# A change to a kernel

A Trainium2 kernel in Tile for eight cores. Each change is traced through the code before it is run; then its result is given, and at the end why.

## The inputs

From the reference program:

~~~python
kernel_name = 'mk_xattn_seq_d1_seqx_r4_28c815'
~~~

The reference program's inputs, by name, type and shape, before any split over the cores:

~~~text
x: bfloat16 [128, 128, 256]
ctx_1024: bfloat16 [128, 128, 256]
L0_xattn_Wq: bfloat16 [256, 256]
L0_xattn_bq: bfloat16 [256]
L0_xattn_Wk: bfloat16 [256, 256]
L0_xattn_bk: bfloat16 [256]
L0_xattn_Wv: bfloat16 [256, 256]
L0_xattn_bv: bfloat16 [256]
L0_xattn_Wo: bfloat16 [256, 256]
L0_xattn_bo: bfloat16 [256]
L0_xattn_ln1_g: bfloat16 [256]
L0_xattn_ln1_b: bfloat16 [256]
L0_xattn_W1: bfloat16 [256, 1024]
L0_xattn_b1: bfloat16 [1024]
L0_xattn_W2: bfloat16 [1024, 256]
L0_xattn_b2: bfloat16 [256]
L0_xattn_ln2_g: bfloat16 [256]
L0_xattn_ln2_b: bfloat16 [256]
~~~

## The kernel

This version passes the check below.

~~~python
import numpy as np
import concourse.bass as bass
import concourse.tile as tile
from concourse import mybir
from concourse.libnrt import CoreAddress, get_dma_mask_from_physical, logical_to_physical_core_id
from concourse.masks import make_identity
F32 = mybir.dt.float32
BF = mybir.dt.bfloat16
I32 = mybir.dt.int32
ACT = mybir.ActivationFunctionType
OP = mybir.AluOpType
ET = mybir.EngineType
EPS = 1e-5
SHIFT = -12.0
P_ = "L0_xattn_"
NB = 16
PBLK = [(0, 2), (2, 2), (4, 4), (8, 4), (12, 4)]
FBLK = [(0, 2), (2, 2), (4, 2), (6, 2), (8, 2), (10, 2), (12, 2), (14, 1), (15, 1)]
CHUNKS = [(0, 2), (2, 2), (4, 2), (6, 2), (8, 2), (10, 2), (12, 2), (14, 1), (15, 1)]
def input_shard_spec():
    ax = ("core_a", "core_b", "hbm")
    return {"x": (ax, None, None), "ctx_1024": (ax, None, None)}
def _peer(arm, rank):
    base = arm.logical - arm.logical % 8
    return CoreAddress.from_physical(logical_to_physical_core_id(base + rank, arm.node_id_4)), \
        logical_to_physical_core_id(base + rank, arm.node_id_4)
LOADS = dict(c0=3.6, wk=3.9, x0=4.4, wq=4.8, prow=4.9, wv=5.2, c1=5.6, x1=6.0, wo=6.4, bob=6.6, c2=7.4, x2=8.2, w1=9.8,
             w2=11.4, c3=12.6, x3=13.4, c4=14.2, x4=15.0)
class _Slot:
    def __init__(self, pool):
        self.pool, self.idx, self.users, self.tile = pool, None, [], None
    @property
    def tag(self):
        return f"{self.pool}{self.idx}"
class _Task:
    def __init__(self, name, eng, prio, fn, deps, slots):
        self.name, self.eng, self.prio, self.fn = name, eng, prio, fn
        self.deps = [d for d in deps if d is not None]
        self.slots = slots
        self.start = self.end = None
        self.on = None
class _Graph:
    LAT = 0.16
    SELF = {"pe": 0.0, "act": 0.14, "dve": 0.13, "pool": 0.11}
    WAIT = 0.04
    def __init__(self, pools):
        self.tasks, self.free = [], {p: [0.0] * n for p, n in pools.items()}
    def slot(self, pool):
        return _Slot(pool)
    def add(self, name, eng, prio, fn, deps=(), slots=()):
        t = _Task(name, eng, prio, fn, list(deps), list(slots))
        for s in t.slots:
            s.users.append(t)
        self.tasks.append(t)
        return t
    def at(self, time):
        t = _Task("load", {}, 0, None, [], [])
        t.start = t.end = time
        t.on = "dma"
        return t
    def run(self, cold=11.0):
        busy = {"pe": 0.0, "act": 0.0, "dve": 0.0, "pool": 0.0}
        todo, order = list(self.tasks), []
        while todo:
            best = {}
            for t in todo:
                if any(d.end is None for d in t.deps):
                    continue
                ready, ok = 0.0, True
                for s in t.slots:
                    if s.idx is None:
                        m = min(self.free[s.pool])
                        if m == float("inf"):
                            ok = False
                            break
                        ready = max(ready, m)
                if not ok:
                    continue
                for e in t.eng:
                    r = ready
                    for d in t.deps:
                        r = max(r, d.end + (self.SELF[e] if d.on == e else self.LAT))
                    r = max(r, busy[e])
                    key = (r + self.WAIT * t.prio, t.prio)
                    if e not in best or key < best[e][0]:
                        best[e] = (key, r, t)
            assert best, "schedule stuck"
            e = min(best, key=lambda q: best[q][1])
            _, r, t = best[e]
            dur = t.eng[e] * (1.7 if e == "pe" and r < cold else 1.0)
            t.start, t.end, t.on = r, r + dur, e
            busy[e] = t.end
            for s in t.slots:
                if s.idx is None:
                    f = self.free[s.pool]
                    s.idx = f.index(min(f))
                    f[s.idx] = float("inf")
                if all(u.end is not None for u in s.users):
                    self.free[s.pool][s.idx] = max(u.end for u in s.users) + self.LAT
            todo.remove(t)
            order.append(t)
        return order
def kernel(tc, ins, outs):
    nc = tc.nc
    out = outs[0]
    x, c = ins["x"], ins["ctx_1024"]
    W = {k: ins[P_ + k] for k in ("Wq", "bq", "Wk", "bk", "Wv", "bv", "Wo", "bo", "ln1_g", "ln1_b",
                                  "W1", "b1", "W2", "b2", "ln2_g", "ln2_b")}
    from contextlib import ExitStack
    with ExitStack() as st:
        cons = st.enter_context(tc.sbuf_pool(name="cons", bufs=1))
        wk = st.enter_context(tc.sbuf_pool(name="wk", bufs=1))
        ps = st.enter_context(tc.psum_pool(name="ps", bufs=1))
        wq = cons.tile([128, 2, 256], BF, name="wq")
        wkk = cons.tile([128, 2, 256], BF, name="wkk")
        wv = cons.tile([128, 2, 256], BF, name="wv")
        wo = cons.tile([128, 2, 256], BF, name="wo")
        w1 = cons.tile([128, 2, 1024], BF, name="w1")
        w2 = cons.tile([128, 8, 256], BF, name="w2")
        xs = [cons.tile([128, n, 256], BF, name=f"xs{i}") for i, (s, n) in enumerate(PBLK)]
        cs = [cons.tile([128, n, 256], BF, name=f"cs{i}") for i, (s, n) in enumerate(PBLK)]
        prow = cons.tile([16, 128], BF, name="prow")
        bob = cons.tile([128, 256], BF, name="bob")
        g2b = cons.tile([128, 256], BF, name="g2b")
        b2b = cons.tile([128, 256], BF, name="b2b")
        b2l = cons.tile([128, 256], BF, name="b2l")
        nc.vector.memset(b2l[:], 0.0)
        def ldc(i):
            s, n = PBLK[i]
            nc.sync.dma_start(out=cs[i][:], in_=c[s:s + n].rearrange("b s d -> s b d"))
        def ldx(i):
            s, n = PBLK[i]
            nc.sync.dma_start(out=xs[i][:], in_=x[s:s + n].rearrange("b s d -> s b d"))
        def ldw(t, n):
            nc.sync.dma_start(out=t[:], in_=W[n].rearrange("(t p) n -> p t n", p=128))
        ldc(0)
        ldw(wkk, "Wk")
        ldx(0)
        ldw(wq, "Wq")
        ldw(wv, "Wv")
        r = 0
        rows = {}
        for n, k in (("bq", 2), ("bv", 2), ("ln1_g", 2), ("ln1_b", 2), ("b1", 8)):
            nc.scalar.dma_start(out=prow[r:r + k, :], in_=W[n].rearrange("(t p) -> t p", p=128))
            rows[n] = r
            r += k
        ldc(1)
        ldx(1)
        ldw(wo, "Wo")
        nc.sync.dma_start(out=bob[:], in_=W["bo"].rearrange("(o n) -> o n", o=1).broadcast_to([128, 256]))
        ldc(2)
        ldx(2)
        ldw(w1, "W1")
        ldw(w2, "W2")
        nc.sync.dma_start(out=b2l[0:1, :], in_=W["ln1_b"].rearrange("(o n) -> o n", o=1))
        nc.sync.dma_start(out=b2l[1:2, :], in_=W["b2"].rearrange("(o n) -> o n", o=1))
        nc.sync.dma_start(out=g2b[:], in_=W["ln2_g"].rearrange("(o n) -> o n", o=1).broadcast_to([128, 256]))
        nc.sync.dma_start(out=b2b[:], in_=W["ln2_b"].rearrange("(o n) -> o n", o=1).broadcast_to([128, 256]))
        ldc(3)
        ldx(3)
        ldc(4)
        ldx(4)
        nc.scalar.preload_act_table_set("natural_log_exp_and_others")
        ident = cons.tile([128, 128], BF, name="ident")
        make_identity(nc, ident[:])
        pidx = cons.tile([128, 1], I32, name="pidx")
        nc.gpsimd.iota(pidx[:], pattern=[[0, 1]], base=0, channel_multiplier=1)
        pbit = cons.tile([128, 1], I32, name="pbit")
        nc.vector.tensor_scalar(pbit[:], pidx[:], 16, None, OP.bitwise_and, OP.bypass)
        me = cons.tile([128, 1], F32, name="me")
        mo = cons.tile([128, 1], F32, name="mo")
        nc.vector.tensor_scalar(me[:], pbit[:], 0, None, OP.is_equal, OP.bypass)
        nc.vector.tensor_scalar(mo[:], pbit[:], 0, None, OP.not_equal, OP.bypass)
        ones2 = cons.tile([128, 128], BF, name="ones2")
        nc.vector.memset(ones2[:], 0.0)
        nc.vector.memset(ones2[0:2, :], 1.0)
        onez = cons.tile([128, 128], BF, name="onez")
        nc.vector.memset(onez[:], 1.0)
        nc.vector.memset(onez[:, 0:1], 0.0)
        epst = cons.tile([128, 1], F32, name="epst")
        nc.vector.memset(epst[:], EPS)
        shift = cons.tile([128, 1], F32, name="shift")
        nc.vector.memset(shift[:], SHIFT)
        vx = cons.tile([128, NB, 16, 17], BF, name="vx")
        nc.gpsimd.memset(vx[:, :, :, 16:17], 1.0)
        rsum = cons.tile([128, NB, 16], F32, name="rsum")
        pc = cons.tile([128, 16], F32, name="pc")
        pcb = cons.tile([128, 16], BF, name="pcb")
        bq = pc[:, rows["bq"]:rows["bq"] + 2]
        bv = pc[:, rows["bv"]:rows["bv"] + 2]
        g1 = pc[:, rows["ln1_g"]:rows["ln1_g"] + 2]
        fb1r = pc[:, rows["b1"]:rows["b1"] + 8]
        fb1 = cons.tile([128, 8], F32, name="fb1")
        dg = cons.tile([128, 2, 128], BF, name="dg")
        bvl = cons.tile([128, 2, 128], BF, name="bvl")
        boz = cons.tile([128, 256], BF, name="boz")
        recv = [cons.tile([128, 7, n * 256], BF, name=f"recv{i}") for i, (s, n) in enumerate(CHUNKS)]
        ysend = [cons.tile([128, n, 256], BF, name=f"ysend{i}") for i, (s, n) in enumerate(CHUNKS)]
        chunk_of = {b: (i, b - s) for i, (s, n) in enumerate(CHUNKS) for b in range(s, s + n)}
        pblk_of = {b: (i, b - s) for i, (s, n) in enumerate(PBLK) for b in range(s, s + n)}
        fblk_of = {b: (i, b - s) for i, (s, n) in enumerate(FBLK) for b in range(s, s + n)}
        cc = st.enter_context(tc.collective(replica_groups=[list(range(8))],
                                            shared_outs=[t[:] for t in recv], sems=len(CHUNKS)))
        gr = _Graph({"mm": 4, "s": 2, "e": 6, "cT": 2, "xT": 2, "ke": 3, "ko": 3, "q": 3, "xb": 6, "cx": 3, "ct": 3,
                     "z": 3, "sm": 8, "xh": 3, "x1T": 8, "h": 2, "yh": 4})
        C = 1 / 1950.0
        def A_(n, ptr=0):
            return (n + 61) / 1200.0 + 0.094 * ptr
        def V_(n, ptr=0, x=1):
            return (n / x + 62) / 960.0 + 0.06 * ptr
        def mm(slot, shape, dt, name):
            slot.tile = ps.tile(shape, dt, name=name, tag=slot.tag)
            return slot.tile
        def sb(slot, shape, dt, name):
            if slot.tile is None:
                slot.tile = wk.tile(shape, dt, name=name, tag=slot.tag)
            return slot.tile
        def evac(eng, dst, src_):
            if eng == "act":
                nc.scalar.copy(dst, src_)
            else:
                nc.vector.tensor_copy(dst, src_)
        L = {n: gr.at(t) for n, t in LOADS.items()}
        m = gr.slot("mm")
        def f_pc(e, m=m):
            p = mm(m, [128, 32], BF, "pcp")
            nc.tensor.transpose(p[:, 0:16], prow[:], ident[0:16, 0:16])
        def f_pc2(e, m=m):
            nc.vector.tensor_copy(pc[:], m.tile[:, 0:16])
        def f_pc3(e, m=m):
            nc.vector.tensor_copy(pcb[:], m.tile[:, 0:16])
        t_pc = gr.add("pc", {"pe": 0.06}, -3.9, f_pc, [L["prow"]], [m])
        t_pc2 = gr.add("pc2", {"dve": 0.08}, -3.9, f_pc2, [t_pc], [m])
        t_pc3 = gr.add("pc3", {"dve": 0.08}, -0.9, f_pc3, [t_pc], [m])
        def f_bvl(e):
            for k in range(2):
                nc.vector.tensor_scalar(bvl[:, k, :], onez[:], bv[:, k:k + 1], None, OP.mult, OP.bypass)
        m = gr.slot("mm")
        def f_bo(e, m=m):
            p = mm(m, [128, 256], F32, "pbo")
            for k in range(2):
                nc.tensor.matmul(p[:], bvl[:, k, :], wo[:, k, :], start=k == 0, stop=k == 1)
        def f_bo2(e, m=m):
            nc.vector.tensor_tensor(boz[:], m.tile[:], bob[:], OP.add)
        t = gr.add("bvl", {"dve": 0.4}, -0.7, f_bvl, [t_pc2])
        t = gr.add("bo", {"pe": 512 * C}, -0.6, f_bo, [t, L["wo"]], [m])
        t_boz = gr.add("bo2", {"dve": V_(256)}, -0.5, f_bo2, [t, L["bob"]], [m])
        m = gr.slot("mm")
        def f_fb(e, m=m):
            p = mm(m, [128, 8], F32, "pb1")
            lb = rows["ln1_b"]
            for f in range(8):
                for k in range(2):
                    nc.tensor.matmul(p[:, f:f + 1], w1[:, k, f * 128:(f + 1) * 128], pcb[:, lb + k:lb + k + 1],
                                     start=k == 0, stop=k == 1)
        def f_fb2(e, m=m):
            nc.vector.tensor_tensor(fb1[:], m.tile[:], fb1r, OP.add)
        def f_dg(e):
            for k in range(2):
                nc.vector.tensor_scalar(dg[:, k, :], ident[:], g1[:, k:k + 1], None, OP.mult, OP.bypass)
        def f_w1(e, k):
            en = nc.vector if e == "dve" else nc.gpsimd
            en.tensor_scalar(w1[:, k, :], w1[:, k, :], g1[:, k:k + 1], None, OP.mult, OP.bypass)
        t = gr.add("fb", {"pe": 0.5}, 1.0, f_fb, [t_pc3, L["w1"]], [m])
        t_ffn = [gr.add("fb2", {"dve": 0.1}, 1.0, f_fb2, [t], [m]), gr.add("dg", {"dve": 0.4}, 1.1, f_dg, [t_pc2])]
        for k in range(2):
            t_ffn.append(gr.add("w1s", {"dve": 0.65}, 1.2, lambda e, k=k: f_w1(e, k), [t, t_pc2]))
        B = [dict() for _ in range(NB)]
        for i, (s0, n) in enumerate(PBLK):
            N = n * 128
            pr = s0 - 2.5
            S_ = {w: gr.slot(w) for w in ("cT", "xT", "ke", "ko", "q")}
            tr = {}
            for wi, (which, src_) in enumerate((("cT", cs[i]), ("xT", xs[i]))):
                for h in range(0, n, 2):
                    w = min(2, n - h)
                    m = gr.slot("mm")
                    def f1(e, m=m, src_=src_, h=h, w=w):
                        p = mm(m, [128, 2, 256], BF, "tp")
                        for j in range(w):
                            for k in range(2):
                                nc.tensor.transpose(p[:, k, j * 128:(j + 1) * 128],
                                                    src_[:, h + j, k * 128:(k + 1) * 128], ident[:])
                    def f2(e, m=m, sl=S_[which], h=h, w=w, which=which):
                        d = sb(sl, [128, 2, 512], BF, which)
                        evac(e, d[:, :, h * 128:(h + w) * 128], m.tile[:, :, 0:w * 128])
                    a = gr.add("tp", {"pe": 256 * w * C}, pr + wi * 0.05, f1, [L[f"{which[0]}{i}"]], [m])
                    tr.setdefault(which, []).append(
                        gr.add("tpe", {"dve": V_(256 * w, 0, 2), "act": A_(256 * w)}, pr + wi * 0.05, f2, [a],
                               [m, S_[which]]))
            kd, qd = [], []
            for t_ in range(2):
                m = gr.slot("mm")
                def f1(e, m=m, t_=t_, sl=S_["cT"], N=N):
                    p = mm(m, [128, 512], F32, "pk")
                    for k in range(2):
                        nc.tensor.matmul(p[:, 0:N], wkk[:, k, t_ * 128:(t_ + 1) * 128], sl.tile[:, k, 0:N],
                                         start=k == 0, stop=k == 1)
                a = gr.add("k", {"pe": 2 * N * C}, pr + 0.1, f1, tr["cT"] + [L["wk"]], [m, S_["cT"]])
                for nm, msk in (("ke", me), ("ko", mo)):
                    def f2(e, m=m, t_=t_, sl=S_[nm], N=N, nm=nm, msk=msk):
                        d = sb(sl, [128, 2, 512], BF, nm)
                        if e == "act":
                            nc.scalar.activation(d[:, t_, 0:N], m.tile[:, 0:N], ACT.Copy, scale=msk[:])
                        else:
                            nc.vector.tensor_scalar(d[:, t_, 0:N], m.tile[:, 0:N], msk[:], None, OP.mult, OP.bypass)
                    kd.append(gr.add("k2", {"dve": V_(N, 1), "act": A_(N, 1)}, pr + 0.1, f2, [a], [m, S_[nm]]))
            for t_ in range(2):
                m = gr.slot("mm")
                def f1(e, m=m, t_=t_, sl=S_["xT"], N=N):
                    p = mm(m, [128, 512], F32, "pq")
                    for k in range(2):
                        nc.tensor.matmul(p[:, 0:N], wq[:, k, t_ * 128:(t_ + 1) * 128], sl.tile[:, k, 0:N],
                                         start=k == 0, stop=k == 1)
                def f2(e, m=m, t_=t_, sl=S_["q"], N=N):
                    d = sb(sl, [128, 2, 512], BF, "q")
                    if e == "act":
                        nc.scalar.activation(d[:, t_, 0:N], m.tile[:, 0:N], ACT.Identity, bias=bq[:, t_:t_ + 1])
                    else:
                        nc.vector.tensor_scalar(d[:, t_, 0:N], m.tile[:, 0:N], bq[:, t_:t_ + 1], None, OP.add,
                                                OP.bypass)
                a = gr.add("q", {"pe": 2 * N * C}, pr + 0.2, f1, tr["xT"] + [L["wq"]], [m, S_["xT"]])
                qd.append(gr.add("q2", {"dve": V_(N, 1), "act": A_(N, 1)}, pr + 0.2, f2, [a, t_pc2], [m, S_["q"]]))
            for h in range(0, n, 2):
                w = min(2, n - h)
                m = gr.slot("mm")
                def f1(e, m=m, h=h, w=w, sl=S_["cT"]):
                    p = mm(m, [128, 2, 256], F32, "pv")
                    for j in range(w):
                        for k in range(2):
                            nc.tensor.matmul(p[:, j], sl.tile[:, k, (h + j) * 128:(h + j + 1) * 128], wv[:, k, :],
                                             start=k == 0, stop=k == 1)
                def f2(e, m=m, b0=s0 + h, w=w):
                    evac(e, vx[:, b0:b0 + w, :, 0:16], m.tile[:, 0:w].rearrange("p b (h e) -> p b h e", h=16))
                a = gr.add("v", {"pe": 512 * w * C}, s0 + h - 1.2, f1, tr["cT"] + [L["wv"]], [m, S_["cT"]])
                a = gr.add("v2", {"dve": V_(256 * w), "act": A_(256 * w)}, s0 + h - 1.2, f2, [a], [m])
                for j in range(w):
                    B[s0 + h + j]["v"] = a
            for j in range(n):
                b = s0 + j
                xb = gr.slot("xb")
                def f(e, xb=xb, j=j, i=i):
                    nc.gpsimd.tensor_tensor(sb(xb, [128, 256], BF, "xb")[:], xs[i][:, j, :], boz[:], OP.add)
                B[b].update(kq=kd + qd, S=S_, xb=xb,
                            txb=gr.add("xb", {"pool": 0.63}, b + 0.3, f, [t_boz, L[f"x{i}"]], [xb]))
        for b in range(NB):
            d = B[b]
            j = pblk_of[b][1]
            o = gr.slot("mm")
            avs = []
            for hf in range(2):
                s_, e_ = gr.slot("s"), gr.slot("e")
                def f_s(e, s_=s_, hf=hf, S_=d["S"], j=j):
                    p = mm(s_, [128, 2, 512], F32, "s")
                    for t_ in range(2):
                        for par in range(2):
                            kk = S_["ke"].tile if par == 0 else S_["ko"].tile
                            for r2 in range(2):
                                rg = hf * 2 + r2
                                nc.tensor.matmul(p[:, r2, (t_ * 2 + par) * 128:(t_ * 2 + par + 1) * 128],
                                                 kk[rg * 32:(rg + 1) * 32, t_, j * 128:(j + 1) * 128],
                                                 S_["q"].tile[rg * 32:(rg + 1) * 32, t_, j * 128:(j + 1) * 128],
                                                 start=True, stop=True, tile_position=(rg * 32, 0))
                def f_e(e, s_=s_, e_=e_):
                    et = sb(e_, [128, 2, 512], BF, "e")
                    nc.scalar.activation(et[:], s_.tile[:], ACT.Exp, bias=shift[:], scale=0.25)
                def f_m(e, e_=e_):
                    v = e_.tile[:].rearrange("p a (h q) -> p (a h) q", q=128)
                    nc.gpsimd.affine_select(out=v, in_=v, pattern=[[0, 8], [1, 128]], compare_op=OP.is_ge, fill=0.0,
                                            base=-1, channel_multiplier=-1)
                def f_av(e, e_=e_, o=o, hf=hf, b=b):
                    if hf == 0:
                        mm(o, [128, 16, 17], F32, "o")
                    for t_ in range(2):
                        for r2 in range(2):
                            for par in range(2):
                                h = t_ * 8 + (hf * 2 + r2) * 2 + par
                                col = (t_ * 2 + par) * 128
                                nc.tensor.matmul(o.tile[:, h, :], e_.tile[:, r2, col:col + 128], vx[:, b, h, :],
                                                 start=True, stop=True)
                ts = gr.add("S", {"pe": 0.35}, b + hf * 0.2, f_s, d["kq"], [s_] + [d["S"][w] for w in ("ke", "ko", "q")])
                te = gr.add("exp", {"act": 1.0}, b + hf * 0.2, f_e, [ts], [s_, e_])
                tm = gr.add("msk", {"pool": 1.035}, b + hf * 0.2, f_m, [te], [e_])
                avs.append(gr.add("AV", {"pe": 0.22}, b + 0.5 + hf * 0.1, f_av, [tm, d["v"]] + avs, [e_, o]))
            cx, ct, z, sm, xh = (gr.slot(w) for w in ("cx", "ct", "z", "sm", "xh"))
            x1 = gr.slot("x1T") if fblk_of[b][1] == 0 else B[b - 1]["x1"]
            d["x1"], d["sm"] = x1, sm
            zp, ctp, xtp = (gr.slot("mm") for _ in range(3))
            fo = fblk_of[b][1] * 128
            def f_n1(e, o=o, b=b):
                nc.vector.tensor_scalar(rsum[:, b, :].rearrange("p (h o) -> p h o", o=1), o.tile[:, :, 16:17], 1e-30,
                                        None, OP.max, OP.bypass)
            def f_n2(e, sm=sm, b=b):
                sb(sm, [128, 32], F32, "sm")
                nc.vector.reciprocal(sm.tile[:, 0:16], rsum[:, b, :])
            def f_n3(e, sm=sm, o=o, cx=cx):
                sb(cx, [128, 16, 16], BF, "cx")
                nc.vector.tensor_tensor(cx.tile[:], o.tile[:, :, 0:16],
                                        sm.tile[:, 0:16].rearrange("p (h o) -> p h o", o=1).broadcast_to([128, 16, 16]),
                                        OP.mult)
            def f_ct(e, cx=cx, ctp=ctp):
                p = mm(ctp, [128, 2, 128], BF, "ctp")
                cxf = cx.tile[:].rearrange("p h e -> p (h e)")
                for k in range(2):
                    nc.tensor.transpose(p[:, k, :], cxf[:, k * 128:(k + 1) * 128], ident[:])
            def f_ct2(e, ctp=ctp, ct=ct):
                evac(e, sb(ct, [128, 2, 128], BF, "ct")[:], ctp.tile[:])
            def f_wo(e, ct=ct, zp=zp):
                p = mm(zp, [128, 256], F32, "zp")
                for k in range(2):
                    nc.tensor.matmul(p[:], ct.tile[:, k, :], wo[:, k, :], start=k == 0, stop=k == 1)
            def f_z(e, zp=zp, z=z, xb=d["xb"]):
                nc.vector.tensor_tensor(sb(z, [128, 256], F32, "z")[:], zp.tile[:], xb.tile[:], OP.add)
            def f_bs(e, z=z, sm=sm):
                nc.vector.bn_stats(sm.tile[:, 16:22], z.tile[:])
            def f_ba(e, sm=sm):
                nc.vector.bn_aggr(sm.tile[:, 22:24], sm.tile[:, 16:22])
            def f_lv(e, sm=sm):
                nc.scalar.activation(sm.tile[:, 24:25], sm.tile[:, 23:24], ACT.Ln, bias=epst[:])
            def f_rs(e, sm=sm):
                nc.scalar.activation(sm.tile[:, 25:26], sm.tile[:, 24:25], ACT.Exp, scale=-0.5)
            def f_xh(e, sm=sm, z=z, xh=xh):
                nc.vector.tensor_scalar(sb(xh, [128, 256], BF, "xh")[:], z.tile[:], sm.tile[:, 22:23],
                                        sm.tile[:, 25:26], OP.subtract, OP.mult)
            def f_x1(e, xh=xh, xtp=xtp):
                p = mm(xtp, [128, 2, 128], BF, "xtp")
                for k in range(2):
                    nc.tensor.transpose(p[:, k, :], xh.tile[:, k * 128:(k + 1) * 128], ident[:])
            def f_x2(e, xtp=xtp, x1=x1, fo=fo):
                evac(e, sb(x1, [128, 2, 512], BF, "x1T")[:, :, fo:fo + 128], xtp.tile[:])
            q = b + 0.6
            t = gr.add("n1", {"dve": 0.081}, q, f_n1, avs, [o])
            t = gr.add("n2", {"dve": 0.169}, q, f_n2, [t], [sm])
            t = gr.add("n3", {"dve": 0.335}, q, f_n3, [t], [sm, o, cx])
            t = gr.add("ct", {"pe": 256 * C}, q + 0.2, f_ct, [t], [cx, ctp])
            t = gr.add("ct2", {"dve": 0.2, "act": 0.264}, q + 0.2, f_ct2, [t], [ctp, ct])
            t = gr.add("wo", {"pe": 512 * C}, q + 0.3, f_wo, [t], [ct, zp])
            t = gr.add("z", {"dve": 0.335}, q + 0.4, f_z, [t, d["txb"]], [zp, z, d["xb"]])
            t = gr.add("bs", {"dve": 0.335}, q + 0.4, f_bs, [t], [z, sm])
            t = gr.add("ba", {"dve": 0.075}, q + 0.4, f_ba, [t], [sm])
            t = gr.add("lv", {"act": 0.19}, q + 0.4, f_lv, [t], [sm])
            t = gr.add("rs", {"act": 0.095}, q + 0.4, f_rs, [t], [sm])
            t = gr.add("xh", {"dve": 0.325}, q + 0.5, f_xh, [t], [sm, z, xh])
            t = gr.add("x1", {"pe": 256 * C}, q + 0.6, f_x1, [t], [xh, xtp])
            d["t_x1"] = gr.add("x2", {"dve": 0.2, "act": 0.264}, q + 0.6, f_x2, [t], [xtp, x1])
        last_in_chunk = {}
        for i, (s0, n) in enumerate(FBLK):
            N = n * 128
            x1, hs = B[s0]["x1"], gr.slot("h")
            xd = [B[s0 + j]["t_x1"] for j in range(n)]
            pr = s0 + n + 0.5
            hd = []
            for f in range(8):
                m = gr.slot("mm")
                def f1(e, m=m, f=f, x1=x1, N=N):
                    p = mm(m, [128, 512], F32, "pf")
                    for k in range(2):
                        nc.tensor.matmul(p[:, 0:N], w1[:, k, f * 128:(f + 1) * 128], x1.tile[:, k, 0:N],
                                         start=k == 0, stop=k == 1)
                def f2(e, m=m, f=f, hs=hs, N=N):
                    ho = sb(hs, [128, 8, 512], BF, "h")[:, f, 0:N]
                    if e == "act":
                        nc.scalar.activation(ho, m.tile[:, 0:N], ACT.Relu, bias=fb1[:, f:f + 1])
                    else:
                        nc.vector.tensor_scalar(ho, m.tile[:, 0:N], fb1[:, f:f + 1], 0.0, OP.add, OP.max)
                a = gr.add("f1", {"pe": 2 * N * C}, pr + f * 0.1, f1, xd + t_ffn, [m, x1])
                hd.append(gr.add("f1e", {"dve": V_(N, 1), "act": A_(N, 1)}, pr + f * 0.1, f2, [a], [m, hs]))
            for j in range(n):
                b = s0 + j
                y, sm, yh, yg = gr.slot("mm"), gr.slot("sm"), gr.slot("yh"), gr.slot("yh")
                q = pr + 1 + j * 0.5
                ci, co = chunk_of[b]
                def f_a(e, y=y, x1=x1, j=j):
                    p = mm(y, [128, 256], F32, "py")
                    nc.tensor.matmul(p[:], ones2[:], b2l[:], start=True, stop=False)
                    for k in range(2):
                        nc.tensor.matmul(p[:, k * 128:(k + 1) * 128], x1.tile[:, k, j * 128:(j + 1) * 128],
                                         dg[:, k, :], start=False, stop=False)
                def f_b(e, f0, f1_, y=y, hs=hs, j=j):
                    for f in range(f0, f1_):
                        nc.tensor.matmul(y.tile[:], hs.tile[:, f, j * 128:(j + 1) * 128], w2[:, f, :], start=False,
                                         stop=f == 7)
                def f_bs(e, y=y, sm=sm):
                    sb(sm, [128, 32], F32, "sm")
                    nc.vector.bn_stats(sm.tile[:, 16:22], y.tile[:])
                def f_ba(e, sm=sm):
                    nc.vector.bn_aggr(sm.tile[:, 22:24], sm.tile[:, 16:22])
                def f_lv(e, sm=sm):
                    nc.scalar.activation(sm.tile[:, 24:25], sm.tile[:, 23:24], ACT.Ln, bias=epst[:])
                def f_rs(e, sm=sm):
                    nc.scalar.activation(sm.tile[:, 25:26], sm.tile[:, 24:25], ACT.Exp, scale=-0.5)
                def f_yh(e, sm=sm, y=y, yh=yh):
                    nc.vector.tensor_scalar(sb(yh, [128, 256], BF, "yh")[:], y.tile[:], sm.tile[:, 22:23],
                                            sm.tile[:, 25:26], OP.subtract, OP.mult)
                def f_yg(e, yh=yh, yg=yg):
                    en = nc.gpsimd if e == "pool" else nc.vector
                    en.tensor_tensor(sb(yg, [128, 256], BF, "yh")[:], yh.tile[:], g2b[:], OP.mult)
                def f_ys(e, yg=yg, ci=ci, co=co):
                    en = nc.gpsimd if e == "pool" else nc.vector
                    en.tensor_tensor(ysend[ci][:, co, :], yg.tile[:], b2b[:], OP.add)
                t = gr.add("f2a", {"pe": 512 * C}, q, f_a, xd + t_ffn + [L["w2"], hd[0]], [y, x1])
                t = gr.add("f2b", {"pe": 1024 * C}, q, lambda e, f=f_b: f(e, 0, 4), [t] + hd[:4], [y, hs])
                t = gr.add("f2c", {"pe": 1024 * C}, q, lambda e, f=f_b: f(e, 4, 8), [t] + hd, [y, hs])
                t = gr.add("ybs", {"dve": 0.335}, q + 0.3, f_bs, [t], [y, sm])
                t = gr.add("yba", {"dve": 0.075}, q + 0.3, f_ba, [t], [sm])
                t = gr.add("ylv", {"act": 0.19}, q + 0.3, f_lv, [t], [sm])
                t = gr.add("yrs", {"act": 0.095}, q + 0.3, f_rs, [t], [sm])
                t = gr.add("yh", {"dve": 0.452}, q + 0.4, f_yh, [t], [sm, y, yh])
                fin = {"pool": 0.625} if b < NB - 4 else {"pool": 0.625, "dve": 0.34}
                t = gr.add("yg", fin, q + 0.5, f_yg, [t], [yh, yg])
                t = gr.add("ys", fin, q + 0.5, f_ys, [t], [yg])
                t.chunk = ci
        def send(i):
            s, n = CHUNKS[i]
            for arm in tc.SwitchCoreId(engines=[ET.Pool, ET.SP], n=128):
                rank = arm.logical % 8
                tgt, tphys = _peer(arm, 0)
                if rank == 0:
                    if i == 0:
                        cc.wait_entry_barrier(synchronizes=[t[:] for t in recv])
                    total = 0
                    for r in range(1, 8):
                        _, ph = _peer(arm, r)
                        total += get_dma_mask_from_physical(ph, tphys).bit_count()
                    nc.sync.dma_start(out=out[s:s + n].rearrange("b s d -> s b d"), in_=ysend[i][:])
                    cc.wait_inc(cc.sems[i], total, acquire=[recv[i][:]])
                    for j in range(n):
                        nc.sync.dma_start(out=out.rearrange("(r b) s d -> s r b d", r=8)[:, 1:8, s + j, :],
                                          in_=recv[i][:, :, j * 256:(j + 1) * 256])
                else:
                    mask = get_dma_mask_from_physical(arm.pa.phys, tphys)
                    cc.remote_dma(recv[i][:, rank - 1, :], ysend[i][:].rearrange("p b d -> p (b d)"),
                                  remote_sem=cc.sems[i], pid=tgt.pnc, routing_id=tgt.rid, dma_engine_mask=mask)
        st.enter_context(tc.manual_schedule(engines={ET.PE, ET.Activation, ET.DVE, ET.Pool}))
        left = [n for s, n in CHUNKS]
        for t in gr.run():
            t.fn(t.on)
            ci = getattr(t, "chunk", None)
            if ci is not None:
                left[ci] -= 1
                if left[ci] == 0:
                    send(ci)
~~~

## The check

Each version is built for the chip and then run in the instruction-level simulator with its race detector on. The run must end, and the outputs must be finite and agree with the reference within bounds. A version can fail by a data race, a semaphore race, a deadlock, NaN or inf, wrong values, a read of memory that it has not written, or a refusal by the build. The simulator fills memory that was never written with NaN and refuses most reads of bytes that still belong to an earlier tile. Tile gives a tile its slot at its first write; tiles of one tag take their slots in the order in which the code first writes them, while other ready work may be reordered; a deadlock over slots is found when the kernel is built.

## Change 1, to the kernel above

~~~diff
--- before.py
+++ after.py
@@ -348,19 +348,21 @@
             j = pblk_of[b][1]
             o = gr.slot("mm")
             avs = []
+            ss = [gr.slot("s") for _ in range(2)]
+            def f_s(e, ss=ss, S_=d["S"], j=j):
+                for hf in range(2):
+                    p = mm(ss[hf], [128, 2, 512], F32, "s")
+                for t_ in range(2):
+                    for par in range(2):
+                        kk = S_["ke"].tile if par == 0 else S_["ko"].tile
+                        for rg in range(4):
+                            nc.tensor.matmul(ss[rg // 2].tile[:, rg % 2, (t_ * 2 + par) * 128:(t_ * 2 + par + 1) * 128],
+                                             kk[rg * 32:(rg + 1) * 32, t_, j * 128:(j + 1) * 128],
+                                             S_["q"].tile[rg * 32:(rg + 1) * 32, t_, j * 128:(j + 1) * 128],
+                                             start=True, stop=True, tile_position=(rg * 32, 0))
+            ts = gr.add("S", {"pe": 0.45}, b, f_s, d["kq"], ss + [d["S"][w] for w in ("ke", "ko", "q")])
             for hf in range(2):
-                s_, e_ = gr.slot("s"), gr.slot("e")
-                def f_s(e, s_=s_, hf=hf, S_=d["S"], j=j):
-                    p = mm(s_, [128, 2, 512], F32, "s")
-                    for t_ in range(2):
-                        for par in range(2):
-                            kk = S_["ke"].tile if par == 0 else S_["ko"].tile
-                            for r2 in range(2):
-                                rg = hf * 2 + r2
-                                nc.tensor.matmul(p[:, r2, (t_ * 2 + par) * 128:(t_ * 2 + par + 1) * 128],
-                                                 kk[rg * 32:(rg + 1) * 32, t_, j * 128:(j + 1) * 128],
-                                                 S_["q"].tile[rg * 32:(rg + 1) * 32, t_, j * 128:(j + 1) * 128],
-                                                 start=True, stop=True, tile_position=(rg * 32, 0))
+                s_, e_ = ss[hf], gr.slot("e")
                 def f_e(e, s_=s_, e_=e_):
                     et = sb(e_, [128, 2, 512], BF, "e")
                     nc.scalar.activation(et[:], s_.tile[:], ACT.Exp, bias=shift[:], scale=0.25)
@@ -378,7 +380,6 @@
                                 col = (t_ * 2 + par) * 128
                                 nc.tensor.matmul(o.tile[:, h, :], e_.tile[:, r2, col:col + 128], vx[:, b, h, :],
                                                  start=True, stop=True)
-                ts = gr.add("S", {"pe": 0.35}, b + hf * 0.2, f_s, d["kq"], [s_] + [d["S"][w] for w in ("ke", "ko", "q")])
                 te = gr.add("exp", {"act": 1.0}, b + hf * 0.2, f_e, [ts], [s_, e_])
                 tm = gr.add("msk", {"pool": 1.035}, b + hf * 0.2, f_m, [te], [e_])
                 avs.append(gr.add("AV", {"pe": 0.22}, b + 0.5 + hf * 0.1, f_av, [tm, d["v"]] + avs, [e_, o]))
~~~

### Trace

1. Hunks in order.
 - Hunk 1, added lines: `ss = [gr.slot("s") for _ in range(2)]` requests both score slots per block. One `f_s` creates two `[128, 2, 512]` F32 PSUM tiles and issues all four row groups inside each `(t_, par)`. One "S" task (0.45, priority `b`) carries `ss` plus the ke, ko and q slots.
 - Hunk 1, removed lines: the per-half slot and `f_s`. `s_` becomes `ss[hf]`.
 - Hunk 2: the per-half "S" task is removed. `exp` of each half now depends on the shared `ts`.
 - No semaphore, DMA or SBUF shape changes.

2. Indices of the new matmul. For rg 0,1,2,3, `ss[rg // 2].tile[:, rg % 2, ...]` gives tile 0 rows 0,1 and tile 1 rows 0,1. The old code had `rg = hf * 2 + r2`, writing `p[:, r2, ...]` of half hf, which is the same map. Columns `(t_ * 2 + par) * 128` run 0, 128, 256, 384. Operands `kk[rg * 32:(rg + 1) * 32, t_, ...]` and q are unchanged, each 32 partitions with `tile_position=(rg * 32, 0)`. The consumer `f_av` reads `e_.tile[:, r2, col:col + 128]` with h = t_*8 + (hf*2+r2)*2 + par, so the values would be right.

3. Do different row tiles meet in one PSUM bank? A row of 512 fp32 is 2048 bytes, one bank. If the two tiles are distinct slots, rg 0..3 use four different banks. The Trainium skill (PSUM) says that different row tiles may not access one bank at the same time; with four banks that is avoided. Each score column is written once with `start=True`, so clearing bits of a bank loses no open sum. This closes, provided `ss[0]` and `ss[1]` really are different slots.

4. PSUM space. Pools: "mm" 4 tags of at most one bank, "s" 2 tags of two banks. 4 + 4 = 8 banks, 16 KiB per partition, exactly full and unchanged.

5. Closures. `f_s` takes `ss=ss, S_=d["S"], j=j` as defaults; `ts` exists before the loop uses `[ts]`. `f_e` reads `s_.tile`, set by `mm(ss[hf], ...)` when S runs, and exp depends on S. Closed.

6. How does the list scheduler handle two unassigned slots of one pool in one task? This is new in this pool and deserves a hand run. The readiness test is, for each slot, `m = min(self.free[s.pool])`, refusing only if `m == float("inf")`. For both entries of `ss` it reads the same list with nothing taken between, so one free slot satisfies both. The assignment loop then does `s.idx = f.index(min(f))` and `f[s.idx] = float("inf")` for each slot in turn.

7. First trip, b = 0: free["s"] = [0.0, 0.0]. `ss[0]` takes index 0, list [inf, 0.0]; `ss[1]` takes index 1, list [inf, inf]. Tags s0 and s1. Good. While both are inf, S(1) is refused.

8. Middle trip. exp of half 0 of block b is scheduled: users of `ss[0]` are S and exp0, both ended, so free = [exp0.end + 0.16, inf]. Half 1 still holds index 1 until its exp is scheduled. If S(b+1) is picked in that state, the test passes with m = exp0.end + 0.16. `ss[0]` takes index 0, list [inf, inf]. `ss[1]` evaluates min(f) = inf, and `f.index(inf)` is 0. Both slots get index 0, tag "s0".

9. Can S(b+1) be picked there? exp1 has r = exp0.end when ACT goes directly to it, which is before S's exp0.end + 0.16; since the engine with the smallest r is picked, exp1 goes first and both entries are finite. But ACT chooses by r + 0.04 * priority. exp1 has priority b + 0.2. Ready ACT work with a lower number goes before it: "lv" of block b-1 has priority (b-1) + 0.6 + 0.4 = b and takes 0.19. Then exp1's r is exp0.end + 0.19, beyond S(b+1) at exp0.end + 0.16. "f1e" of older blocks takes about (256+61)/1200 + 0.094 = 0.358 on ACT, and "q2", "k2", "tpe" of coming input blocks have `pr = s0 - 2.5` and so on, also lower and longer. Any of these starting at exp0.end opens the window, if PE reaches S(b+1) within it.

10. Does PE reach it? S(b+1) needs `d["kq"]`, often done earlier because a PBLK covers 2 or 4 blocks. PE also has FFN work with lower priority numbers, which can push S(b+1) past exp1. So each trip is conditional, but there are 15 transitions from block 0 to block 15. The exact timetable cannot be completed on paper; the window being hit at least once is likely.

11. Consequence with both tags s0. `ps` has `bufs=1`, so the tag has one slot. In `f_s`, at t_=0, par=0: rg 0 and rg 1 write tile A (`ss[0]`), giving A the slot. rg 2 writes tile B (`ss[1]`), its first write, which needs A released. A's release waits for all its accessors, including A's matmuls at the next `(t_, par)` and exp0. Those matmuls come later on PE, whose order is fixed by `tc.manual_schedule(engines={ET.PE, ...})`. PE waits on its own later instruction: a cycle, found when the kernel is built.

12. Would the index ever differ, making the fault milder? `ss[0]` starts at 0 and exp0 has a lower priority number than exp1 at equal readiness, so index 0 is freed first each time and the lone free index is 0. The duplicate is therefore s0 twice, not a cross assignment. If both entries are finite but index 1 later, S only waits longer on real hardware than the model believed; that is harmless.

13. The "assert best" in the scheduler: could it get stuck? S needs only one finite entry, and exps need only S and an e slot of 6, which are freed by AV. AV of a block needs "o" from "mm", as before. Closed.

14. Other pairs in one task of one pool: `[yh, yg]` are both "yh", but yh is assigned earlier by its own task, so only one is unassigned. Only `ss` breaks the allocator's assumption.

15. Weighing. Values, banks and operands close. The allocator gives two tiles one single-buffered tag whenever S(b+1) is chosen between the two exps of block b, and the interleaved row groups then form a PE cycle. That is likely over 15 transitions, though dependent on the timetable; a slot deadlock at build is forecast.

Verdict before the run: it deadlocks (chance of passing: 24 in 100).

### Result

The version deadlocked.

~~~text
concourse.bass_interp.DeadlockException: Deadlock detected!
Tile s_472 (needed by I-475, InstMatmult from kernel.py::359) is waiting for a slot of tag 's0' of pool 'ps' (bufs=1); all of that tag's slots are held by s_471.
Tile xb_517 (needed by I-518, InstTensorTensor from kernel.py::343) is waiting for a slot of tag 'xb0' of pool 'wk' (bufs=1); all of that tag's slots are held by xb_277.
If the tiles on a line above must be live at the same time, raise bufs= for their tag or give some of them another tag.
Core 0, ins I-476, InstMatmult from kernel.py::359 deadlocked waiting for instruction I-475, InstMatmult from kernel.py::359 to start in instruction I-476
Core 0, ins I-477, InstMatmult from kernel.py::359 deadlocked waiting for instruction I-476, InstMatmult from kernel.py::359 to start in instruction I-477
Core 0, ins I-481, InstMatmult from kernel.py::359 deadlocked waiting for instruction I-477, InstMatmult from kernels/tile_own_c
~~~

## Trying a fix

Steps 8 and 11 found it: s_471 and s_472 are one block's two `ss` tiles, both tagged 's0', and I-475 waits inside `f_s`. The readiness test must demand as many finite entries as the task has unassigned slots. The xb0 line likely follows from the halted PE.

~~~diff
--- before.py
+++ after.py
@@ -70,5 +70,5 @@
                 for s in t.slots:
                     if s.idx is None:
-                        m = min(self.free[s.pool])
+                        m = sorted(self.free[s.pool])[sum(u.idx is None and u.pool == s.pool for u in t.slots) - 1]
                         if m == float("inf"):
                             ok = False
~~~

For S the test now reads the second smallest entry, so S waits until both exps of the previous block are scheduled, and its two tiles take s0 and s1. Tasks with one new slot keep their old minimum. PSUM stays at 8 banks. The remaining risk is the changed timetable: `y` and `o` tiles could hold all four "mm" slots and trip `assert best`, but lower priority numbers of older work make that unlikely. Chance of passing: 87 in 100.

The patched version passed the check.

The run confirms that the patched test closes the slot deadlock: the build completes and the check passes, so the four "mm" slots did not stop the list scheduler either. The version was not run on a chip. The patch cures the fault and keeps the interleaved row groups; S of the next block is held until both exps are scheduled, which its two tiles require anyway. No other printed task brings two unassigned slots of one pool.

## Why change 1 failed

The rule comes from `_Graph.run`: a minimum over a pool's free times proves that one index is free, so it is a sound test only for a task that brings one unassigned slot of that pool. In the kernel before the change each "S" task brought one "s" slot, and a finite minimum guaranteed an index that nobody held. A task that brings n such slots needs n finite entries before it may be placed. Here the second slot took the first one's index, so two tiles shared the single-buffered tag 's0', and the first write of the second waited for a release that needs later matmuls of the same `f_s`.

On a chip. The build stops while the instructions are being ordered, so no program exists and nothing reaches a chip.

The trace in hindsight. The forecast was right. Steps 6, 8 and 11 decided it, and they hold. The result settles the doubt left in steps 9 and 10: the window between the two exps was hit at least once, on s0 as step 12 derived. What held back the second exp is not printed; those two steps estimated the timetable.

Step 14 says "Only `ss` breaks the allocator's assumption"; against the code this holds, since the task `yh` carries `[sm, y, yh]`, with one slot of the pool "yh", and `yg` adds one unassigned slot. The `ke` and `ko` slots belong to different pools. No second fault appeared when the patched version was checked.

To carry over. When a change makes one task of a hand-written list scheduler request two slots of one pool, check that the readiness test counts the free slots and that picking the minimum cannot return an index already taken.
